# A change to a kernel

A Trainium2 kernel in Tile for eight cores. Each change is traced through the code before it is run; then its result is given, and at the end why.

## The inputs

From the reference program:

~~~python
kernel_name = 'mk_seq_preln_d1_jaxref_r8_c1e600'
_drawn_inputs = setup_float32
def setup_float32(seed: int=0):
    np.random.seed(seed)
    _w = jnp.asarray
    def _L0_attn_setup():
        import jax, jax.numpy as jnp
        import numpy as np
        import math
        N_HEADS = 16
        def _rope_tables(seq_len, head_dim):
            pos = jnp.arange(seq_len, dtype=jnp.float32)
            freqs = jnp.exp(jnp.arange(0, head_dim, 2, dtype=jnp.float32) * (-math.log(10000.0) / head_dim))
            angles = pos[:, None] * freqs[None, :]
            cos_emb = jnp.zeros((seq_len, head_dim), jnp.float32).at[:, 0::2].set(jnp.cos(angles))
            sin_emb = jnp.zeros((seq_len, head_dim), jnp.float32).at[:, 1::2].set(jnp.sin(angles))
            return (cos_emb, sin_emb)
        key = jax.random.key(0)
        ks = jax.random.split(key, 5)
        B, S, D = (2, 256, 128)
        scale = 1.0 / math.sqrt(D)
        return {'x': jax.random.normal(ks[0], (B, S, D), jnp.float32), 'Wq': jax.random.normal(ks[1], (D, D), jnp.float32) * scale, 'Wk': jax.random.normal(ks[2], (D, D), jnp.float32) * scale, 'Wv': jax.random.normal(ks[3], (D, D), jnp.float32) * scale, 'Wo': jax.random.normal(ks[4], (D, D), jnp.float32) * scale}
    _L0_attn_in = _L0_attn_setup()
    def _L0_ffn_setup():
        import jax, jax.numpy as jnp
        import numpy as np
        B, S, H, F, E = (4, 256, 128, 512, 8)
        key = jax.random.key(0)
        ks = jax.random.split(key, 8)
        s = 1.0 / np.sqrt(H)
        sf = 1.0 / np.sqrt(F)
        return {'x': jax.random.normal(ks[0], (B, S, H), jnp.float32), 'wr': jax.random.uniform(ks[1], (H, E), jnp.float32, -s, s), 'br': jax.random.uniform(ks[2], (E,), jnp.float32, -s, s), 'w1': jax.random.uniform(ks[3], (E, H, F), jnp.float32, -s, s), 'b1': jax.random.uniform(ks[4], (E, F), jnp.float32, -s, s), 'w2': jax.random.uniform(ks[5], (E, F, H), jnp.float32, -sf, sf), 'b2': jax.random.uniform(ks[6], (E, H), jnp.float32, -sf, sf)}
    _L0_ffn_in = _L0_ffn_setup()
    _d = {'L0_attn_x': _L0_attn_in['x'], 'L0_attn_Wq': _L0_attn_in['Wq'], 'L0_attn_Wk': _L0_attn_in['Wk'], 'L0_attn_Wv': _L0_attn_in['Wv'], 'L0_attn_Wo': _L0_attn_in['Wo'], 'L0_ffn_wr': _L0_ffn_in['wr'], 'L0_ffn_br': _L0_ffn_in['br'], 'L0_ffn_w1': _L0_ffn_in['w1'], 'L0_ffn_b1': _L0_ffn_in['b1'], 'L0_ffn_w2': _L0_ffn_in['w2'], 'L0_ffn_b2': _L0_ffn_in['b2']}
    _x0 = _d['L0_attn_x']
    _d['L0_attn_x'] = jax.random.normal(jax.random.fold_in(jax.random.key(0), 1), (4, 1024, 128), dtype=_x0.dtype)
    del _x0
    return _d
def setup_float32(seed=0):
    import zlib
    import numpy as np
    out = dict(_drawn_inputs(seed))
    spreads = {}
    factors = {'L0_ffn_b1': 3.119}
    for name, (base, spread) in spreads.items():
        noise = np.random.default_rng([zlib.crc32(name.encode()), seed]).standard_normal(out[name].shape)
        drawn = base * np.exp(spread * noise) if base else spread * noise
        out[name] = jnp.asarray(drawn.astype(out[name].dtype))
    for name, factor in factors.items():
        out[name] = (out[name] * factor).astype(out[name].dtype)
    return out
def setup_inputs():
    return {k: jnp.asarray(v).astype(jnp.bfloat16) for k, v in setup_float32(0).items()}
~~~

## The kernel

This version passes the check below.

~~~python
import math
import ml_dtypes
import numpy as np
import concourse.bass as bass
from concourse import mybir
DT = mybir.dt
A = mybir.AluOpType
AF = mybir.ActivationFunctionType
AX = mybir.AxisListType.X
ENG = mybir.EngineType
BF, F32, F16 = DT.bfloat16, DT.float32, DT.float16
S, D, H, HD, E, F = 1024, 128, 16, 8, 8, 512
EPS = 1e-5
NT = 4
P = "L0_attn_"
G = "L0_ffn_"
def input_shard_spec():
    return {P + "x": (("core_a", "core_b"), None, None)}
def _tables():
    pos = np.arange(S, dtype=np.float64)
    fr = np.exp(np.arange(0, HD, 2, dtype=np.float64) * (-math.log(10000.0) / HD))
    ang = pos[:, None] * fr[None, :]
    t = np.zeros((2, 128, 512), np.float64)
    for half in range(2):
        for q in range(NT):
            tok = half * 512 + np.arange(128) * NT + q
            cols = q * 128 + np.arange(128)
            for j in range(4):
                for i in range(4):
                    t[half, 32 * j + 2 * i, cols] = np.cos(ang[tok, i])
                    t[half, 32 * j + 2 * i + 1, cols] = -np.sin(ang[tok, i])
                t[half, 32 * j + 8, cols] = 1.0
    sel = np.zeros((128, 512), np.float32)
    for h in range(H):
        g, j = divmod(h, 4)
        for r in range(8):
            sel[h * 8 + 2 * (r // 2), g * 128 + 32 * j + r] = 1.0
    ident = np.eye(128, dtype=np.float32)
    cb = np.concatenate([sel, ident], 1).astype(ml_dtypes.bfloat16)
    bcol = np.zeros((128, 1), np.float32)
    for j in range(4):
        bcol[32 * j + 8] = 1.0
    iota = np.tile(np.arange(8, dtype=np.float32)[None], (128, 1))
    cf = np.concatenate([bcol, iota], 1).astype(np.float32)
    return t.astype(np.float16), cb, cf
def kernel(tc, ins, outs):
    nc = tc.nc
    tab_np, cb_np, cf_np = _tables()
    tab_d = nc.inline_tensor(tab_np, name="rope_tab")
    cb_d = nc.inline_tensor(cb_np, name="const_bf")
    cf_d = nc.inline_tensor(cf_np, name="const_f32")
    x_d = ins[P + "x"]
    out = outs[0]
    V = nc.vector
    kp = tc.sbuf_pool(name="keep", bufs=1)
    wp = tc.sbuf_pool(name="work", bufs=2)
    ep = tc.sbuf_pool(name="pexp", bufs=5)
    ppv = tc.psum_pool(name="ppv", bufs=1)
    pms = tc.psum_pool(name="pms", bufs=1)
    with kp as kp, wp as wp, ep as ep, ppv as ppv, pms as pms:
        with tc.manual_schedule(engines={ENG.PE, ENG.Activation, ENG.DVE, ENG.SP}):
            _body(tc, nc, ins, out, x_d, tab_d, cb_d, cf_d, kp, wp, ep, ppv, pms)
def _body(tc, nc, ins, out, x_d, tab_d, cb_d, cf_d, kp, wp, ep, ppv, pms):
    V, T, ACT, PL = nc.vector, nc.tensor, nc.scalar, nc.gpsimd
    psc_cm = tc.psum_pool(name="psc", bufs=2)
    psc = psc_cm.__enter__()
    def view(ap, shape, dt):
        ap = ap[: shape[0], :]
        if dt == BF:
            ap = ap.bitcast(BF)
        ap = ap[:, : int(np.prod(shape[1:]))]
        if len(shape) == 3:
            ap = ap.rearrange("p (a b) -> p a b", b=shape[2])
        return ap
    def ms(shape, dt=F32):
        return view(pms.tile([128, 512], F32, name="ms")[:], shape, dt)
    half = nc.sync.partition_id() % 2
    hs = [half, 1 - half]
    xo = [kp.tile([128, 4, 128], BF, name=f"xo{s}") for s in range(2)]
    tab = [kp.tile([128, 512], F16, name=f"tab{s}") for s in range(2)]
    cb = kp.tile([128, 640], BF, name="cb")
    cf = kp.tile([128, 9], F32, name="cf")
    wq = kp.tile([128, 128], BF, name="wq")
    wk = kp.tile([128, 128], BF, name="wk")
    wv = kp.tile([128, 128], BF, name="wv")
    wo_ = kp.tile([128, 128], BF, name="wo_")
    w1 = kp.tile([128, E, F], BF, name="w1")
    w2 = [kp.tile([128, E, 128], BF, name=f"w2_{c}") for c in range(4)]
    wr = kp.tile([128, E], BF, name="wr")
    br = kp.tile([1, E], BF, name="br")
    b1 = kp.tile([E, F], BF, name="b1")
    b2 = kp.tile([E, 128], BF, name="b2")
    xr = x_d[0].rearrange("(h p q) d -> h p q d", h=2, q=NT)
    sel, ident = cb[:, 0:512], cb[:, 512:640]
    bcol, iota8 = cf[:, 0:1], cf[:, 1:9]
    ACT.dma_start(out=wq[:], in_=ins[P + "Wq"][:, :])
    ACT.dma_start(out=cb[:], in_=cb_d[:, :])
    SP = nc.sync
    SP.dma_start(out=xo[0][:], in_=xr[bass.ds(hs[0], 1)].squeeze(0))
    SP.dma_start(out=wk[:], in_=ins[P + "Wk"][:, :])
    SP.dma_start(out=xo[1][:], in_=xr[bass.ds(hs[1], 1)].squeeze(0))
    SP.dma_start(out=tab[0][:], in_=tab_d[bass.ds(hs[0], 1)].squeeze(0))
    SP.dma_start(out=cf[:], in_=cf_d[:, :])
    SP.dma_start(out=wv[:], in_=ins[P + "Wv"][:, :])
    SP.dma_start(out=tab[1][:], in_=tab_d[bass.ds(hs[1], 1)].squeeze(0))
    SP.dma_start(out=wo_[:], in_=ins[P + "Wo"][:, :])
    SP.dma_start(out=wr[:], in_=ins[G + "wr"][:, :])
    SP.dma_start(out=br[:], in_=ins[G + "br"][:].unsqueeze(0))
    SP.dma_start(out=b1[:], in_=ins[G + "b1"][:, :])
    SP.dma_start(out=b2[:], in_=ins[G + "b2"][:, :])
    SP.dma_start(out=w1[:], in_=ins[G + "w1"][:, :, :].rearrange("e h f -> h e f"))
    w2r = ins[G + "w2"][:, :, :].rearrange("e (c f) h -> c f e h", c=4)
    for c in range(4):
        SP.dma_start(out=w2[c][:], in_=w2r[c])
    epsc = kp.tile([128, 1], F32, name="epsc")
    PL.memset(epsc[:], EPS)
    scr = kp.tile([128, 1], F32, name="scr")
    vsp = [kp.tile([128, 4, H, 9], BF, name=f"vsp{s}") for s in range(2)]
    PL.memset(vsp[0][:], 1.0)
    mhalf = kp.tile([128, 4], F32, name="mhalf")
    PL.memset(mhalf[:], -0.5)
    ones_b = kp.tile([1, 128], BF, name="ones_b")
    PL.memset(ones_b[:], 1.0)
    PL.memset(vsp[1][:], 1.0)
    xnT = [kp.tile([128, 4, 128], BF, name=f"xnT{s}") for s in range(2)]
    ksp = [[kp.tile([128, 512], BF, name=f"ksp{g}{s}") for s in range(2)] for g in range(4)]
    q0 = [kp.tile([128, 128], BF, name=f"q0{g}") for g in range(4)]
    qsp = [None] + [kp.tile([128, 4, 128], BF, name=f"qsp{b}") for b in range(1, 4)]
    wtq = kp.tile([128, 512], BF, name="wtq")
    wtk = kp.tile([128, 512], BF, name="wtk")
    wvT = kp.tile([128, 128], BF, name="wvT")
    woT = kp.tile([128, 128], BF, name="woT")
    ACT.activation(scr[:], epsc[:], AF.Sqrt)
    pw = psc.tile([128, 3, 512], F32, name="sc")
    T.matmul(pw[:, 0, :], lhsT=wq[:], rhs=sel, start=True, stop=True)
    ACT.activation(wtq[:], pw[:, 0, :], AF.Copy)
    pj = psc.tile([128, 3, 512], F32, name="sc")
    T.matmul(pj[:, 0, :], lhsT=wk[:], rhs=sel, start=True, stop=True)
    pre = ppv.tile([128, 512], F32, name="pv")
    def spin0(n, cols):
        for _ in range(n):
            T.matmul(pre[:, 0:cols], lhsT=ident, rhs=sel[:, 0:cols], start=True, stop=True)
    spin0(4, 512)
    class LN:
        pass
    ln = []
    for s in range(2):
        o = LN()
        o.st = kp.tile([128, 4, 6], F32, name=f"st{s}")
        o.m2, o.d2, o.v2, o.rs, o.ve = (kp.tile([128, 4], F32, name=f"{n}{s}") for n in ("m2", "d2", "v2", "rs", "ve"))
        o.xn = [kp.tile([128, 128], BF, name=f"xn{s}{q}") for q in range(4)]
        ln.append(o)
    def bnst(s):
        for q in range(4):
            V.bn_stats(ln[s].st[:, q, :], xo[s][:, q, :])
    def var(s):
        o = ln[s]
        V.tensor_tensor(o.d2[:], o.st[:, :, 1], o.st[:, :, 4], A.subtract)
        V.tensor_tensor(o.v2[:], o.st[:, :, 2], o.st[:, :, 5], A.add)
        V.tensor_tensor(o.d2[:], o.d2[:], o.d2[:], A.mult)
        V.scalar_tensor_tensor(o.v2[:], o.d2[:], 32.0, o.v2[:], A.mult, A.add)
    def mean(s):
        o = ln[s]
        V.tensor_tensor(o.m2[:], o.st[:, :, 1], o.st[:, :, 4], A.add)
        V.tensor_scalar(o.m2[:], o.m2[:], 0.5, None, A.mult)
    def norm(s, q):
        o = ln[s]
        V.tensor_scalar(o.xn[q][:], xo[s][:, q, :], o.m2[:, q : q + 1], o.rs[:, q : q + 1], A.subtract, A.mult)
    bnst(0)
    var(0)
    mean(0)
    ACT.activation(ln[0].ve[:], ln[0].v2[:], AF.Sqrt, scale=1.0 / 128, bias=epsc[:])
    ACT.activation(wtk[:], pj[:, 0, :], AF.Copy)
    ACT.activation(scr[:], epsc[:], AF.Exp)
    def bn1(q):
        V.bn_stats(ln[1].st[:, q, :], xo[1][:, q, :])
    bn1(0)
    V.reciprocal(ln[0].rs[:], ln[0].ve[:])
    pt = ms([128, 4, 128], BF)
    for q in range(4):
        norm(0, q)
        T.transpose(pt[:, q, :], ln[0].xn[q][:], ident)
        spin0(1 if q < 3 else 5, 128)
    bn1(1)
    bn1(2)
    bn1(3)
    V.tensor_copy(xnT[0][:], pt)
    var(1)
    V.tensor_scalar(ln[1].ve[:], ln[1].v2[:], 1.0 / 128, EPS, A.mult, A.add)
    PL.tensor_tensor(ln[1].rs[:], ln[1].ve[:], mhalf[:], A.pow)
    mean(1)
    def kproj(g, s, dst):
        T.matmul(
            dst,
            lhsT=wtk[:, g * 128 : g * 128 + 128],
            rhs=xnT[s][:].rearrange("p q t -> p (q t)"),
            start=True,
            stop=True,
        )
        V.scalar_tensor_tensor(ksp[g][s][:], dst, bcol, tab[s][:], A.add, A.mult)
    def qmm(b, g, dst):
        T.matmul(dst, lhsT=wtq[:, g * 128 : g * 128 + 128], rhs=xnT[0][:, b, :], start=True, stop=True)
    def qblock(b):
        dst = ms([128, 4, 128])
        for g in range(4):
            qmm(b, g, dst[:, g, :])
        V.tensor_tensor(
            qsp[b][:], dst, tab[0][:, b * 128 : b * 128 + 128].unsqueeze(1).to_broadcast([128, 4, 128]), A.mult
        )
    def vproj(s):
        pp = ms([128, 4, 128])
        for q in range(4):
            T.matmul(pp[:, q, :], lhsT=xnT[s][:, q, :], rhs=wvT[:], start=True, stop=True)
        V.tensor_copy(vsp[s][:, :, :, 0:8], pp.rearrange("p q (h r) -> p q h r", r=8))
    def q0rope(g):
        V.tensor_tensor(q0[g][:], pj[:, 2, g * 128 : g * 128 + 128], tab[0][:, 0:128], A.mult)
    def full_ppv():
        return ppv.tile([128, 512], F32, name="pv")
    qmm(0, 0, pj[:, 1, 0:128])
    V.tensor_tensor(q0[0][:], pj[:, 1, 0:128], tab[0][:, 0:128], A.mult)
    kproj(0, 0, pw[:, 0, :])
    for g in range(1, 4):
        qmm(0, g, pj[:, 2, g * 128 : g * 128 + 128])
    q0rope(1)
    kproj(1, 0, full_ppv()[:])
    T.matmul(pj[:, 0, 0:128], lhsT=wv[:], rhs=ident, start=True, stop=True)
    ACT.activation(wvT[:], pj[:, 0, 0:128], AF.Copy)
    for g in range(2, 4):
        q0rope(g)
    def start1():
        for q in range(4):
            norm(1, q)
        kproj(2, 0, ms([128, 512]))
    def start2():
        pt = view(full_ppv()[:], [128, 4, 128], BF)
        for q in range(4):
            T.transpose(pt[:, q, :], ln[1].xn[q][:], ident)
        vproj(0)
        V.tensor_copy(xnT[1][:], pt)
    def wo_t():
        pp = ms([128, 128])
        T.matmul(pp, lhsT=wo_[:], rhs=ident, start=True, stop=True)
        V.tensor_copy(woT[:], pp)
    def qb(b):
        return lambda: qblock(b)
    def kp_(g, s):
        return lambda: kproj(g, s, ms([128, 512]))
    chain = [
        ("M", 0, 1 if f is wo_t else 4, f)
        for f in (
            start1, start2, kp_(3, 0), kp_(0, 1), kp_(1, 1), lambda: vproj(1),
            kp_(2, 1), kp_(3, 1), qb(1), wo_t, qb(2), qb(3),
        )
    ]
    pvt = {}
    ctxq = [kp.tile([128, 128], BF, name=f"ctxq{b}") for b in range(4)]
    def qk(grp, warm=0):
        sc = psc.tile([128, 3, 512], F32, name="sc")
        for _ in range(warm):
            T.matmul(sc[:, 2, :], lhsT=ident, rhs=sel, start=True, stop=True)
        for a in range(4):
            for u, (b, g, m, j) in enumerate(grp):
                q = q0[g][32 * j : 32 * j + 32, :] if b == 0 else qsp[b][32 * j : 32 * j + 32, g, :]
                T.matmul(
                    sc[:, u, a * 128 : a * 128 + 128],
                    lhsT=ksp[g][m][32 * j : 32 * j + 32, a * 128 : a * 128 + 128],
                    rhs=q,
                    start=True,
                    stop=True,
                )
        n = len(grp)
        pe = ep.tile([128, 3, 512], BF, name="pe")
        ACT.activation(pe[:, :n, :], sc[:, :n, :], AF.Exp, scale=1.0 / math.sqrt(HD))
        return pe
    def normctx(b, h0, h1):
        n = h1 - h0
        rc = wp.tile([128, n, 1], F32, name="rc")
        V.reciprocal(rc[:], pvt[b][0][:, h0:h1, 8:9])
        V.tensor_tensor(
            ctxq[b][:, h0 * 8 : h1 * 8].rearrange("p (j r) -> p j r", r=8),
            pvt[b][0][:, h0:h1, 0:8],
            rc[:].to_broadcast([128, n, 8]),
            A.mult,
        )
    def two_runs(full, c0):
        step = 144 - c0
        return full[:, c0 : c0 + 2 * step].rearrange("p (a c) -> p a c", a=2)[:, :, 0:9]
    def pv(unit, pe, u):
        b, g, m, j = unit
        h = 4 * g + j
        first = b not in pvt
        if first:
            full = ppv.tile([128, 512], F32, name="pv")
            pvt[b] = full[:, 0:144].rearrange("p (h r) -> p h r", r=9), full
        for a in range(4):
            T.matmul(
                two_runs(pvt[b][1], 9 * h),
                lhsT=pe[:, u, a * 128 : a * 128 + 128],
                rhs=vsp[m][:, a, h, :].unsqueeze(1).to_broadcast([128, 2, 9]),
                start=first and a == 0,
                stop=m == 1 and a == 3,
                skip_group_check=True,
            )
    x1s = [kp.tile([128, 128], F32, name=f"x1_{b}") for b in range(4)]
    ohs = [kp.tile([128, E], F32, name=f"oh_{b}") for b in range(4)]
    ohTs = [kp.tile([E, 128], BF, name=f"ohT_{b}") for b in range(4)]
    hst = [kp.tile([128, 4, 128], F32, name=f"hst_{b}") for b in range(3)]
    hT = [[kp.tile([128, 2, 128], BF, name=f"hT_{b}{c}") for c in range(2)] for b in range(4)]
    ob = [kp.tile([128, n, 128], BF, name=f"ob{n}{i}") for i, n in enumerate((2, 1, 1))]
    env = {}
    def ctx_t(b, pt):
        T.matmul(pt, lhsT=ctxq[b][:], rhs=ident, start=True, stop=True)
        cT = wp.tile([128, 128], BF, name="cT")
        V.tensor_copy(cT[:], pt)
        env["cT", b] = cT
    def wo(b, py):
        T.matmul(py, lhsT=env["cT", b][:], rhs=woT[:], start=True, stop=True)
        x1 = x1s[b]
        V.tensor_tensor(x1[:], py, xo[0][:, b, :], A.add)
        st2 = wp.tile([128, 6], F32, name="st2")
        mv = wp.tile([128, 2], F32, name="mv")
        V.bn_stats(st2[:], x1[:])
        V.bn_aggr(mv[:], st2[:])
        ve = wp.tile([128, 1], F32, name="ve")
        V.tensor_scalar(ve[:], mv[:, 1:2], EPS, None, A.add)
        r2 = wp.tile([128, 1], F32, name="r2")
        PL.tensor_tensor(r2[:], ve[:], mhalf[:, 0:1], A.pow)
        env["ln", b] = mv, r2
    def ln_post(b):
        mv, r2 = env["ln", b]
        xn2 = wp.tile([128, 128], F32, name="xn2")
        V.tensor_scalar(xn2[:], x1s[b][:], mv[:, 0:1], r2[:], A.subtract, A.mult)
        hi = wp.tile([128, 128], BF, name="hi")
        V.tensor_copy(hi[:], xn2[:])
        lo = wp.tile([128, 128], BF, name="lo")
        V.tensor_tensor(lo[:], xn2[:], hi[:], A.subtract)
        env["hl", b] = hi, lo
    def x_t(b, px, st):
        for i in range(2):
            T.matmul(px[:, i, :], lhsT=env["hl", b][i][:], rhs=ident, start=st, stop=True, skip_group_check=True)
        xT = wp.tile([128, 2, 128], BF, name="xT")
        V.tensor_copy(xT[:], px)
        env["xT", b] = xT
    def router(b, pr, st):
        xT = env["xT", b]
        T.matmul(pr, lhsT=xT[:, 0, :], rhs=wr[:], start=st, stop=False, skip_group_check=True)
        T.matmul(pr, lhsT=xT[:, 1, :], rhs=wr[:], start=False, stop=False, skip_group_check=True)
        T.matmul(pr, lhsT=ones_b[:], rhs=br[:], start=False, stop=True, skip_group_check=True)
        m8 = wp.tile([128, 8], F32, name="m8")
        i8 = wp.tile([128, 8], DT.uint32, name="i8")
        lg = wp.tile([128, E], F32, name="lg")
        V.tensor_copy(lg[:], pr)
        V.max(m8[:], lg[:])
        V.max_index(i8[:], m8[:], lg[:])
        oh = wp.tile([128, E], BF, name="oh")
        V.tensor_scalar(oh[:], iota8, i8[:, 0:1], None, A.is_equal)
        PL.tensor_copy(ohs[b][:], oh[:])
        env["oh", b] = oh
    def oh_t(b, po):
        T.matmul(po, lhsT=env["oh", b][:], rhs=ident, start=True, stop=True)
        V.tensor_copy(ohTs[b][:], po)
    def xm_alloc(b):
        env["xm", b] = [wp.tile([128, 4, 128], BF, name=f"xm{i}") for i in range(2)]
        return env["xm", b]
    def xm_mul(b, i, mask):
        V.tensor_tensor(
            env["xm", b][i][:], mask, env["xT", b][:, 0, :].unsqueeze(1).to_broadcast([128, 4, 128]), A.mult
        )
    def f1mm(b, fc, e, dst):
        if e < E:
            T.matmul(
                dst,
                lhsT=w1[:, e, fc * 128 : fc * 128 + 128],
                rhs=env["xm", b][e // 4][:, e % 4, :],
                start=e == 0,
                stop=False,
            )
        else:
            T.matmul(dst, lhsT=b1[:, fc * 128 : fc * 128 + 128], rhs=ohTs[b][:], start=False, stop=True)
    def masks(b, pm):
        oh = env["oh", b]
        for e in range(E):
            T.transpose(pm[:, e, :], oh[:, e : e + 1].to_broadcast([128, 128]), ident)
        xm_alloc(b)
        for i in range(2):
            xm_mul(b, i, pm[:, 4 * i : 4 * i + 4, :])
    f1 = []
    free = [True]
    def f1_push(b):
        def part(c2, lo, hi):
            def go():
                if lo == 0:
                    env["ph"] = ms([128, 2, 128])
                for k in range(lo, hi):
                    f1mm(b, 2 * c2 + k // 9, k % 9, env["ph"][:, k // 9, :])
                if hi == 18:
                    V.tensor_copy(hst[b][:, 2 * c2 : 2 * c2 + 2, :], env["ph"])
            return go
        for c2 in range(2):
            f1.extend([(k == 2, part(c2, 6 * k, 6 * k + 6)) for k in range(3)])
    def spin(n):
        cur = pvt[max(pvt)][1] if pvt else None
        for _ in range(n):
            if cur is not None:
                T.matmul(
                    cur[:, 144:248], lhsT=ident, rhs=sel[:, 0:104], start=False, stop=False, skip_group_check=True
                )
    def masks_f1(b):
        masks(b, ms([128, 8, 128], BF))
    def oh_f1(b):
        oh_t(b, ms([E, 128]))
        f1_push(b)
    def ffn_chain(b):
        def reg(c0, c1):
            return pvt[b + 1][1][:, c0:c1]
        return [
            ("M", 1, 1, lambda: ctx_t(b, ms([128, 128]))),
            ("M", 1, 1, lambda: wo(b, ms([128, 128]))),
            ("N", 1, 0, lambda: ln_post(b)),
            ("P", 1, 2, lambda: x_t(b, reg(256, 512).rearrange("p (a t) -> p a t", a=2), False)),
            ("P", 1, 0, lambda: router(b, reg(248, 256), False)),
            ("M", 2, 8, lambda: masks_f1(b)),
            ("M", 1, 1, lambda: oh_f1(b)),
        ]
    units = []
    for b in range(4):
        if b == 0:
            order = [(g, m) for m in range(2) for g in range(4)]
        else:
            order = [(g, m) for g in range(4) for m in range(2)]
        units += [(b, g, m, j) for g, m in order for j in range(4)]
    groups = [units[i : i + 3] for i in range(0, len(units), 3)]
    tick = [0]
    def choose():
        tick[0] += 1
        did, n, fns = False, 0, []
        if chain:
            kind, delay, cost, fn = chain[0]
            if tick[0] >= env.get("last", 0) + delay and (kind != "M" or free[0]):
                chain.pop(0)
                fns.append(fn)
                env["last"] = tick[0]
                did = kind == "M"
                n = cost * 128
        if not did and f1:
            free[0], fn = f1.pop(0)
            fns.insert(0, fn)
            n += 683
        return n, fns
    def fill(want=880):
        n, fns = choose()
        spin(-(-(want - n) // 104))
        for fn in fns:
            fn()
    pes = [qk(groups[0])]
    fill()
    pes.append(qk(groups[1], 3))
    fill()
    todo = []
    for i, grp in enumerate(groups):
        if i + 2 < len(groups):
            pes.append(qk(groups[i + 2], 2 if i < 2 else 0))
        todo += [(unit, pes[i], u) for u, unit in enumerate(grp)]
        done = None
        while todo and done is None:
            unit, pe, u = todo.pop(0)
            pv(unit, pe, u)
            if unit[1:] == (3, 1, 3):
                done = unit[0]
        n, fns = choose()
        if i + 2 < len(groups):
            spin(-(-(880 - n) // 104))
        if done is not None:
            normctx(done, 0, 16)
            if done < 3:
                chain += ffn_chain(done)
                env["last"] = tick[0]
        for fn in fns:
            fn()
    print("left", len(f1), len(chain))
    while chain:
        fill(0)
    psc_cm.__exit__(None, None, None)
    with tc.psum_pool(name="pt", bufs=4) as ptl, tc.psum_pool(name="pch", bufs=2) as pch:
        _tail(locals())
def _tail(L):
    class O:
        pass
    o = O()
    o.__dict__.update(L)
    tc, nc, V, T, ACT, PL, SP = o.tc, o.nc, o.V, o.T, o.ACT, o.PL, o.SP
    env, kp, wp, ptl, hT, hst, ohTs, ohs, x1s, ob, w2, b2, ident = (
        o.env, o.kp, o.wp, o.ptl, o.hT, o.hst, o.ohTs, o.ohs, o.x1s, o.ob, o.w2, o.b2, o.ident
    )
    ms = o.ms
    def bank():
        return ptl.tile([128, 512], F32, name="t")[:]
    def cbank(shape, dt=F32):
        return o.view(o.pch.tile([128, 512], F32, name="c")[:], shape, dt)
    def gelu(b, c2, src):
        ACT.activation(hT[b][c2][:], src, AF.Gelu)
    for b in range(2):
        for c2 in range(2):
            gelu(b, c2, hst[b][:, 2 * c2 : 2 * c2 + 2, :])
    def ffn1(b):
        for c2 in range(2):
            ph = cbank([128, 2, 128])
            for c in range(2):
                for e in range(9):
                    o.f1mm(b, 2 * c2 + c, e, ph[:, c, :])
                    if e in (2, 5, 8):
                        yield
            gelu(b, c2, ph)
    pfs = {}
    def select(b, eh):
        pr = wp.tile([128, 4, 128], BF, name=f"prod{eh}")
        pfv = pfs[b][eh].rearrange("p (e h) -> p e h", e=4)
        if eh == 0:
            for e in range(4):
                ACT.activation(pr[:, e, :], pfv[:, e, :], AF.Copy, scale=ohs[b][:, e : e + 1])
        else:
            V.tensor_tensor(pr[:], pfv, ohs[b][:, 4:8].unsqueeze(2).to_broadcast([128, 4, 128]), A.mult)
        env["prod", b, eh] = pr
    def mm2(b):
        pfs[b] = [bank() for _ in range(2)]
        order = [(eh, c) for eh in range(2) for c in range(4)]
        if b == 3:
            order = [(0, 0), (0, 1), (1, 0), (1, 1), (0, 2), (0, 3), (1, 2), (1, 3)]
        for eh, c in order:
            T.matmul(
                pfs[b][eh],
                lhsT=hT[b][c // 2][:, c % 2, :],
                rhs=w2[c][:, 4 * eh : 4 * eh + 4, :].rearrange("p e h -> p (e h)"),
                start=c == 0,
                stop=c == 3,
            )
            if c == 3:
                select(b, eh)
            yield
    def acc2(b):
        po = o.ppv.tile([128, 512], F32, name="pv")[:, 0:128]
        prod = [env["prod", b, eh] for eh in range(2)]
        T.matmul(po, lhsT=ohTs[b][:], rhs=b2[:], start=True, stop=False)
        if b < 3:
            V.tensor_tensor(prod[0][:], prod[0][:], prod[1][:], A.add)
            prod = prod[:1]
        n = 4 * len(prod)
        for e in range(n):
            T.matmul(po, lhsT=ident, rhs=prod[e // 4][:, e % 4, :], start=False, stop=e == n - 1)
        V.tensor_tensor(ob[max(b - 1, 0)][:, b if b < 2 else 0, :], po, x1s[b][:], A.add)
        yield
    def bg():
        while o.f1:
            o.f1.pop(0)[1]()
            yield
        for c2 in range(2):
            gelu(2, c2, hst[2][:, 2 * c2 : 2 * c2 + 2, :])
        yield from mm2(0)
        yield from mm2(1)
        yield from acc2(0)
        yield from mm2(2)
        yield from acc2(1)
    w = bg()
    def more(n):
        for _ in range(n):
            next(w, None)
    more(2)
    o.ctx_t(3, cbank([128, 128]))
    more(2)
    o.wo(3, cbank([128, 128]))
    more(9)
    o.ln_post(3)
    more(1)
    o.x_t(3, cbank([128, 2, 128]), True)
    more(2)
    o.router(3, cbank([128, 8]), True)
    more(4)
    o.masks(3, ms([128, 8, 128], BF))
    more(3)
    o.oh_t(3, cbank([E, 128]))
    for _ in ffn1(3):
        pass
    more(100)
    dst = o.out[:, :, :].flatten().rearrange("(r p q) -> p r q", r=8, p=128)
    ev = [kp.tile([128, 8, n * 128], BF, name=f"ev{i}") for i, n in enumerate((2, 1, 1))]
    def exchange(i):
        n = (2, 1, 1)[i] * 128
        c0 = (0, 256, 384)[i]
        src = ob[i][:].rearrange("p t d -> p (t d)")
        with tc.collective(replica_groups=[list(range(8))], shared_outs=[ev[i][:]], sems=1) as cc:
            (recv,) = cc.sems
            inc = cc.remote_dma_broadcast_einops(ev[i][:], src, remote_sem=recv, repeat="R p f -> S p R f")
            cc.wait_inc(recv, inc if isinstance(inc, int) else 16, acquire=[ev[i][:]])
        SP.dma_start(out=dst[:, :, c0 : c0 + n], in_=ev[i][:])
    exchange(0)
    m3 = mm2(3)
    for _ in range(4):
        next(m3)
    for _ in acc2(2):
        pass
    exchange(1)
    for _ in m3:
        pass
    for _ in acc2(3):
        pass
    exchange(2)
~~~

## The check

Each version is built for the chip and then run in the instruction-level simulator with its race detector on. The run must end, and the outputs must be finite and agree with the reference within bounds. A version can fail by a data race, a semaphore race, a deadlock, NaN or inf, wrong values, a read of memory that it has not written, or a refusal by the build. The simulator fills memory that was never written with NaN and refuses most reads of bytes that still belong to an earlier tile. Tile gives a tile its slot at its first write; tiles of one tag take their slots in the order in which the code first writes them, while other ready work may be reordered; a deadlock over slots is found when the kernel is built. The race detector takes semaphore waits and drains, with what follows from them, as order. Queue order serves between TensorE's matmuls and transposes, except in the row-tile case below; on another engine it does not order a compute instruction's write after an earlier compute instruction's read, whatever the distance. It also counts as data races, when nothing orders them, two engines on one PSUM bank and 32-partition quadrant, reads included; two matmuls from different row tiles of one tiling mode into one bank and quadrant; and two Pool instructions in which different Q7 cores both read or both write the same 16 partitions, the cores being counted from each operand's start partition. A wait on an engine's compute instruction covers its earlier compute instructions. Most reads of SBUF or PSUM bytes last written under another tensor's name are refused, padding included.

## Change 1, to the kernel above

~~~diff
--- before.py
+++ after.py
@@ -9,6 +9,7 @@
 AX = mybir.AxisListType.X
 ENG = mybir.EngineType
 BF, F32, F16 = DT.bfloat16, DT.float32, DT.float16
+LIMIT = 60.0
 S, D, H, HD, E, F = 1024, 128, 16, 8, 8, 512
 EPS = 1e-5
 NT = 4
@@ -245,16 +246,96 @@
         return lambda: qblock(b)
     def kp_(g, s):
         return lambda: kproj(g, s, ms([128, 512]))
+    wtg = kp.tile([128, 2, 64], BF, name="wtg")
+    def guard(s):
+        if s == 0:
+            for i, w in enumerate((wtq, wtk)):
+                PL.tensor_copy(
+                    wtg[:, i, :].rearrange("p (h r) -> p h r", r=4),
+                    w[:].rearrange("p (h r) -> p h r", r=32)[:, :, 0:8:2],
+                )
+        dst = ms([128, 512])
+        T.matmul(
+            dst,
+            lhsT=wtg[:].rearrange("p a b -> p (a b)"),
+            rhs=xnT[s][:].rearrange("p q t -> p (q t)"),
+            start=True,
+            stop=True,
+        )
+        V.tensor_reduce(gmax[:, s : s + 1], dst, axis=AX, op=A.max, apply_absolute_value=True)
+    def flag():
+        gm = kp.tile([128, 1], BF, name="gm")
+        gr = kp.tile([1, 128], F32, name="gr")
+        gp = kp.tile([1, 64], F32, name="gp")
+        gb = kp.tile([1, 16], F32, name="gb")
+        g1 = kp.tile([1, 1], F32, name="g1")
+        V.tensor_tensor(gm[:], gmax[:, 0:1], gmax[:, 1:2], A.max)
+        row = ms([1, 128])
+        T.matmul(row, lhsT=gm[:], rhs=ident, start=True, stop=True)
+        V.tensor_copy(gr[:], row)
+        V.tensor_tensor(gp[:], gr[:, 0:64], gr[:, 64:128], A.mult)
+        V.reduce_sum(gb[:], gp[:].rearrange("p (h r) -> p h r", r=4), axis=AX)
+        V.reduce_max(g1[:], gb[:], axis=AX)
+        V.tensor_scalar(unsafe[:], g1[:], LIMIT * math.sqrt(HD), None, A.is_gt)
+    def slow(nlast):
+        nm = len(groups) - nlast
+        V.memset(spread[:], 0.0)
+        for b in range(4):
+            for g in range(4):
+                qa = q0[g][:] if b == 0 else qsp[b][:, g, :]
+                for j in range(4):
+                    r = slice(32 * j, 32 * j + 32)
+                    sc = psc.tile([128, 3, 512], F32, name="sc")
+                    for m in range(2):
+                        T.matmul(sc[:, m, :], lhsT=qa[r, :], rhs=ksp[g][m][r, :], start=True, stop=True)
+                    mx = wp.tile([128, 1], F32, name="mx")
+                    V.reduce_max(mx[:], sc[:, 0:2, :].rearrange("p a b -> p (a b)"), axis=AX)
+                    c = g * 128 + 32 * j + 8
+                    V.tensor_scalar(spread[:, c : c + 1], mx[:], -1.0, None, A.mult)
+                pm = ms([128, 128])
+                T.matmul(pm, lhsT=spread[:, g * 128 : g * 128 + 128], rhs=ident, start=True, stop=True)
+                V.tensor_tensor(qa, qa, pm, A.add)
+        bank = pvt[3]
+        for b in range(4):
+            pvt[b] = bank
+        seen = set()
+        redo = [list(l) for l in f1_done]
+        for i in range(nm):
+            pe = qk(groups[i], pe=pslow[i % 2])
+            for u, unit in enumerate(groups[i]):
+                b = unit[0]
+                pv(unit, pe, u, first=b not in seen)
+                seen.add(b)
+                if unit[1:] == (3, 1, 3):
+                    normctx(b, 0, 16)
+                    steps = [
+                        lambda: ctx_t(b, ms([128, 128])),
+                        lambda: wo(b, ms([128, 128])),
+                        lambda: ln_post(b),
+                        lambda: x_t(b, ms([128, 2, 128]), True),
+                        lambda: router(b, ms([128, E]), True),
+                        lambda: masks(b, ms([128, 8, 128], BF)),
+                        lambda: oh_t(b, ms([E, 128])),
+                    ]
+                    for fn in steps[: len(steps) - (len(chain) if b == 2 else 0)] + redo[b]:
+                        fn()
+        for i in range(nm, len(groups)):
+            qk(groups[i], pe=pes[i])
     chain = [
         ("M", 0, 1 if f is wo_t else 4, f)
         for f in (
             start1, start2, kp_(3, 0), kp_(0, 1), kp_(1, 1), lambda: vproj(1),
             kp_(2, 1), kp_(3, 1), qb(1), wo_t, qb(2), qb(3),
+            lambda: guard(0), lambda: guard(1), flag,
         )
     ]
+    gmax = kp.tile([128, 2], F32, name="gmax")
+    unsafe = kp.tile([1, 1], DT.int32, name="unsafe")
+    spread = kp.tile([128, 512], BF, name="spread")
+    pslow = [kp.tile([128, 3, 512], BF, name=f"pslow{i}") for i in range(2)]
     pvt = {}
     ctxq = [kp.tile([128, 128], BF, name=f"ctxq{b}") for b in range(4)]
-    def qk(grp, warm=0):
+    def qk(grp, warm=0, pe=None):
         sc = psc.tile([128, 3, 512], F32, name="sc")
         for _ in range(warm):
             T.matmul(sc[:, 2, :], lhsT=ident, rhs=sel, start=True, stop=True)
@@ -269,7 +350,8 @@
                     stop=True,
                 )
         n = len(grp)
-        pe = ep.tile([128, 3, 512], BF, name="pe")
+        if pe is None:
+            pe = ep.tile([128, 3, 512], BF, name="pe")
         ACT.activation(pe[:, :n, :], sc[:, :n, :], AF.Exp, scale=1.0 / math.sqrt(HD))
         return pe
     def normctx(b, h0, h1):
@@ -285,11 +367,11 @@
     def two_runs(full, c0):
         step = 144 - c0
         return full[:, c0 : c0 + 2 * step].rearrange("p (a c) -> p a c", a=2)[:, :, 0:9]
-    def pv(unit, pe, u):
+    def pv(unit, pe, u, first=None):
         b, g, m, j = unit
         h = 4 * g + j
-        first = b not in pvt
-        if first:
+        if first is None and b not in pvt:
+            first = True
             full = ppv.tile([128, 512], F32, name="pv")
             pvt[b] = full[:, 0:144].rearrange("p (h r) -> p h r", r=9), full
         for a in range(4):
@@ -297,7 +379,7 @@
                 two_runs(pvt[b][1], 9 * h),
                 lhsT=pe[:, u, a * 128 : a * 128 + 128],
                 rhs=vsp[m][:, a, h, :].unsqueeze(1).to_broadcast([128, 2, 9]),
-                start=first and a == 0,
+                start=bool(first) and a == 0,
                 stop=m == 1 and a == 3,
                 skip_group_check=True,
             )
@@ -308,37 +390,41 @@
     hT = [[kp.tile([128, 2, 128], BF, name=f"hT_{b}{c}") for c in range(2)] for b in range(4)]
     ob = [kp.tile([128, n, 128], BF, name=f"ob{n}{i}") for i, n in enumerate((2, 1, 1))]
     env = {}
+    def held(name, b, shape, dt):
+        if (name, b) not in env:
+            env[name, b] = kp.tile(shape, dt, name=f"{name}_{b}")
+        return env[name, b]
     def ctx_t(b, pt):
         T.matmul(pt, lhsT=ctxq[b][:], rhs=ident, start=True, stop=True)
-        cT = wp.tile([128, 128], BF, name="cT")
+        cT = held("cT", b, [128, 128], BF)
         V.tensor_copy(cT[:], pt)
         env["cT", b] = cT
     def wo(b, py):
         T.matmul(py, lhsT=env["cT", b][:], rhs=woT[:], start=True, stop=True)
         x1 = x1s[b]
         V.tensor_tensor(x1[:], py, xo[0][:, b, :], A.add)
-        st2 = wp.tile([128, 6], F32, name="st2")
-        mv = wp.tile([128, 2], F32, name="mv")
+        st2 = held("st2", b, [128, 6], F32)
+        mv = held("mv", b, [128, 2], F32)
         V.bn_stats(st2[:], x1[:])
         V.bn_aggr(mv[:], st2[:])
-        ve = wp.tile([128, 1], F32, name="ve")
+        ve = held("ve", b, [128, 1], F32)
         V.tensor_scalar(ve[:], mv[:, 1:2], EPS, None, A.add)
-        r2 = wp.tile([128, 1], F32, name="r2")
+        r2 = held("r2", b, [128, 1], F32)
         PL.tensor_tensor(r2[:], ve[:], mhalf[:, 0:1], A.pow)
         env["ln", b] = mv, r2
     def ln_post(b):
         mv, r2 = env["ln", b]
-        xn2 = wp.tile([128, 128], F32, name="xn2")
+        xn2 = held("xn2", b, [128, 128], F32)
         V.tensor_scalar(xn2[:], x1s[b][:], mv[:, 0:1], r2[:], A.subtract, A.mult)
-        hi = wp.tile([128, 128], BF, name="hi")
+        hi = held("hi", b, [128, 128], BF)
         V.tensor_copy(hi[:], xn2[:])
-        lo = wp.tile([128, 128], BF, name="lo")
+        lo = held("lo", b, [128, 128], BF)
         V.tensor_tensor(lo[:], xn2[:], hi[:], A.subtract)
         env["hl", b] = hi, lo
     def x_t(b, px, st):
         for i in range(2):
             T.matmul(px[:, i, :], lhsT=env["hl", b][i][:], rhs=ident, start=st, stop=True, skip_group_check=True)
-        xT = wp.tile([128, 2, 128], BF, name="xT")
+        xT = held("xT", b, [128, 2, 128], BF)
         V.tensor_copy(xT[:], px)
         env["xT", b] = xT
     def router(b, pr, st):
@@ -346,22 +432,21 @@
         T.matmul(pr, lhsT=xT[:, 0, :], rhs=wr[:], start=st, stop=False, skip_group_check=True)
         T.matmul(pr, lhsT=xT[:, 1, :], rhs=wr[:], start=False, stop=False, skip_group_check=True)
         T.matmul(pr, lhsT=ones_b[:], rhs=br[:], start=False, stop=True, skip_group_check=True)
-        m8 = wp.tile([128, 8], F32, name="m8")
-        i8 = wp.tile([128, 8], DT.uint32, name="i8")
-        lg = wp.tile([128, E], F32, name="lg")
+        m8 = held("m8", b, [128, 8], F32)
+        i8 = held("i8", b, [128, 8], DT.uint32)
+        lg = held("lg", b, [128, E], F32)
         V.tensor_copy(lg[:], pr)
         V.max(m8[:], lg[:])
         V.max_index(i8[:], m8[:], lg[:])
-        oh = wp.tile([128, E], BF, name="oh")
+        oh = held("oh", b, [128, E], BF)
         V.tensor_scalar(oh[:], iota8, i8[:, 0:1], None, A.is_equal)
         PL.tensor_copy(ohs[b][:], oh[:])
         env["oh", b] = oh
     def oh_t(b, po):
         T.matmul(po, lhsT=env["oh", b][:], rhs=ident, start=True, stop=True)
         V.tensor_copy(ohTs[b][:], po)
-    def xm_alloc(b):
-        env["xm", b] = [wp.tile([128, 4, 128], BF, name=f"xm{i}") for i in range(2)]
-        return env["xm", b]
+    for b in range(4):
+        env["xm", b] = [kp.tile([128, 4, 128], BF, name=f"xm{b}{i}") for i in range(2)]
     def xm_mul(b, i, mask):
         V.tensor_tensor(
             env["xm", b][i][:], mask, env["xT", b][:, 0, :].unsqueeze(1).to_broadcast([128, 4, 128]), A.mult
@@ -381,14 +466,15 @@
         oh = env["oh", b]
         for e in range(E):
             T.transpose(pm[:, e, :], oh[:, e : e + 1].to_broadcast([128, 128]), ident)
-        xm_alloc(b)
         for i in range(2):
             xm_mul(b, i, pm[:, 4 * i : 4 * i + 4, :])
     f1 = []
+    f1_done = [[], [], []]
     free = [True]
     def f1_push(b):
         def part(c2, lo, hi):
             def go():
+                f1_done[b].append(go)
                 if lo == 0:
                     env["ph"] = ms([128, 2, 128])
                 for k in range(lo, hi):
@@ -458,6 +544,13 @@
     fill()
     todo = []
     for i, grp in enumerate(groups):
+        if i == len(groups) - 2:
+            while not free[0]:
+                fill(0)
+            assert not todo
+            reg = nc.values_load(unsafe[0:1, 0:1], engines=[ENG.PE, ENG.Activation, ENG.DVE, ENG.Pool], min_val=0, max_val=1)
+            with tc.If(reg != 0):
+                slow(2)
         if i + 2 < len(groups):
             pes.append(qk(groups[i + 2], 2 if i < 2 else 0))
         todo += [(unit, pes[i], u) for u, unit in enumerate(grp)]
@@ -477,7 +570,6 @@
                 env["last"] = tick[0]
         for fn in fns:
             fn()
-    print("left", len(f1), len(chain))
     while chain:
         fill(0)
     psc_cm.__exit__(None, None, None)
~~~

### Trace

1. The hunks, in order.
 - `LIMIT = 60.0`, a constant.
 - New `wtg`, `guard`, `flag` and `slow`. `guard` and `flag` use the one-bank tag "ms". `slow` uses "sc" (2 slots of 3 banks), "ms", a new work tag "mx", `spread` and `pslow`.
 - `chain` grows from 12 to 15 entries. `gmax`, `unsafe`, `spread`, `pslow` are added to the keep pool.
 - `qk` takes an optional `pe`; `pv` takes an optional `first`.
 - `held(name, b, ...)` makes keep-pool tiles named `f"{name}_{b}"`, replacing work-pool tiles cT, st2, mv, ve, r2, xn2, hi, lo, xT, m8, i8, lg, oh.
 - `xm_alloc` goes; eight `xm{b}{i}` tiles are made up front.
 - `f1_done` records the FFN parts run.
 - At i == len(groups) - 2, a register load of `unsafe` and a `tc.If` around `slow(2)`. The print goes.

2. `pv`. On the main path `first` is None. If b is new it becomes True and a bank is made; otherwise `bool(None)` is False. That matches the old `first and a == 0`. In `slow`, `pvt[b] = bank` is set for all b, so no bank is made there, and `first=b not in seen` gives one start per block. This is equivalent on the main path.

3. Does the longer chain disturb the schedule? 128 units make 43 groups, the last of 2. Two fills come first, so group i runs at tick i + 3. Unit 31 lies in group 10, tick 13, where guard(1) and flag remain. They run at ticks 14 and 15, then block 0: ctx_t 16, wo 17, ln_post 18, x_t 19, router 20, masks 22, oh 23. Router runs at i = 17, before block 1 ends at i = 21 (unit 63), so its region of `pvt[1]` is still live. Block 1 runs ctx_t at 27 after three f1 parts, router at 31, masks 33, oh 34. Block 2 ends at i = 31, tick 34; ctx_t 35, router 39, the f1 parts of block 1 at 37 to 42, masks 43.

4. State at i = 41. `free[0]` is True after the sixth part, `chain` holds only `oh_f1(2)`, and `todo` was emptied at i = 40 (units 120 to 122), so the assertion holds. `slow` skips exactly one step for b == 2, the one still in `chain`. `redo[2]` is empty and `pvt[3]` exists since unit 96 (group 32). After the branch `oh_f1(2)` runs at tick 44 and one f1 part at 45; the other five drain in `bg()` before `masks(3)` takes "ms". Consistent.

5. New operands. `w[:]...[:, :, 0:8:2]` is [128,16,4], as is the `wtg` view, both in SBUF, so Pool may copy. In `guard` the output is 512 fp32, one bank. `flag` multiplies a [128,1] column by ident into [1,128]; both DVE halves then lie on partition 0. `unsafe` is one int32, written by `V.tensor_scalar(unsafe[:], ...)` at tick 15, before the load. With projections of spread near 1, four products of maxima near 4 give about 64 to 80, under 60·√8 ≈ 170, so the branch is expected not to be taken. How the branch is lowered is not printed. Keep-pool growth is a few tens of KiB at most in a pool far from full; no space question.

6. Do the `held` names meet existing names in the keep pool? First, what decides the tag: `pw`, `pj` and `sc` are different variables, all `name="sc"` in a pool with bufs=2. Three separate tags of two 3-bank slots would need 18 banks, while ppv and pms leave 6 of 8. So the `name` sets the tag, and equal names share the `bufs` slots; the keep pool has bufs=1.

7. The list. `cT_b`, `st2_b`, `mv_b`, `r2_b`, `xn2_b`, `hi_b`, `lo_b`, `xT_b`, `m8_b`, `i8_b`, `lg_b`: no earlier keep tile has these. `ve_b` differs from the old `ve0`, `ve1`. `xm00` onward are new. That leaves `oh_b`. Existing: `ohs = [kp.tile([128, E], F32, name=f"oh_{b}") for b in range(4)]`. New: `oh = held("oh", b, [128, E], BF)`, giving `kp.tile(shape, dt, name="oh_0")` for b = 0. Both are tag "oh_0" in one pool with one slot. Before the change, oh was a work-pool tile, so the names never met.

8. Consequence in `router(0, ...)`, tick 20. `ohs[0]` was requested earlier but has not been written, so it holds no slot. First write: `V.tensor_scalar(oh[:], iota8, i8[:, 0:1], None, A.is_equal)`; oh takes the only slot. Next: `PL.tensor_copy(ohs[b][:], oh[:])`, the first write of `ohs[0]`, which needs that slot. The slot frees only when oh is released, after all its accesses. One of those is this very copy's read of oh; others are the transposes in `masks` and the matmul in `oh_t`. So the copy waits for a release that depends on the copy itself.

9. Could another order escape it? Oh must be written before the copy that reads it, so Pool being free to reorder changes nothing. Could a second slot exist? `kp = tc.sbuf_pool(name="keep", bufs=1)` says no. Differing shape or dtype does not help either, since a tag's slots are sized to its largest tile. The cycle does not depend on the branch: the router call at tick 20 is on the main path. The same cycle stands for `oh_1` to `oh_3`.

10. Weighing. The rewritten schedule, `pv` and the guard arithmetic hold on the printed lines. The collision of "oh_{b}" is certain on every order, and slot cycles are found at build, before any value or race could appear. The forecast is a deadlock over the single "oh_0" slot, reported while the kernel is built.

Verdict before the run: it deadlocks (chance of passing: 4 in 100).

### Result

The version deadlocked.

~~~text
concourse.bass_interp.DeadlockException: Deadlock detected!
Tile oh_0_290 (needed by I-1062, InstTensorCopy from kernel.py::443) is waiting for a slot of tag 'oh_0' (without tag= or offset=, a tile's tag is its name) of pool 'keep' (bufs=1); all of that tag's slots are held by oh_0_1060.
Tile oh_1_291 (needed by I-1497, InstTensorCopy from kernel.py::443) is waiting for a slot of tag 'oh_1' (without tag= or offset=, a tile's tag is its name) of pool 'keep' (bufs=1); all of that tag's slots are held by oh_1_1495.
Tile oh_2_292 (needed by I-1825, InstTensorCopy from kernel.py::443) is waiting for a slot of tag 'oh_2' (without tag= or offset=, a tile's tag is its name) of pool 'keep' (bufs=1); all of that tag's slots are held by oh_2_1823.
If the tiles on a line above must be live at the same time, raise bufs= for their tag or give some of them another tag.
Core 0, ins I-1980, BassTileConditionalBlock from kernel.py::552 deadlocked waiting for instruction I-1062, InstTensorCopy from kernel.py::443 to complete in instruction I-1980
Core 0, ins I-1980, BassTileConditionalBlock from kernel.py::552 deadlocked waiting for instruction I-1497, InstTensorCopy from kernel.py::443 to complete in instruction I-1980
Core 0, ins I-3710, InstMatmult from kernel.py::378 deadlocked waiting for instruction I-3699, InstActivation from kernel.py::355 to complete in instruction I-3710
Core 0, ins I-3710, InstMatmult from kernel.py::378 deadlocked waiting for instruction I-3413, InstReciprocal from kernel.py::360 to complete in instruction I-3710
Core 0, ins I-3710, InstMatmult from kernel.py::378 deadlocked waiting for instruction I-3414, InstTensorTensor from kernel.py::361 to complete in instruction I-3710
Core 0, ins I-3710, InstMatmult from kernel.py::378 deadlocked waiting for instruction I-3499, InstMatmult from kernel.py::378 to start in instruction I-3710
[cut]
~~~

## Trying a fix

Steps 7 and 8 found it. The message's oh_0_1060 is the `held("oh", b, ...)` tile, oh_0_290 is `ohs[0]`, and I-1062 is the `PL.tensor_copy` between them. The lines for oh_1 and oh_2 repeat it. A separate tag repairs it; renaming the new tile suffices.

~~~diff
--- before.py
+++ after.py
@@ -439,5 +439,5 @@
         V.max(m8[:], lg[:])
         V.max_index(i8[:], m8[:], lg[:])
-        oh = held("oh", b, [128, E], BF)
+        oh = held("ohw", b, [128, E], BF)
         V.tensor_scalar(oh[:], iota8, i8[:, 0:1], None, A.is_equal)
         PL.tensor_copy(ohs[b][:], oh[:])
~~~

The bf16 tile becomes `ohw_0` to `ohw_3`, names no other keep tile has, while `ohs` keeps `oh_0` to `oh_3`, so the copy's source and destination have separate slots. `env["oh", b]` is still set at the end of `router`, so `masks` and `oh_t` read the right tile. The cost is 64 bytes of data per partition before padding. The remaining risk is a fault hidden in the `tc.If`, its register load or the branch body, none of which has run yet. Chance of passing: 80 in 100.

The patched version passed the check.

The run confirms the cause: with the bf16 tile under its own name, the program builds and passes; it was not run on a chip. The patch cures the fault for the check and adds no order. A separate tag is not the only repair: as the message says, more slots for the shared tag would also let both tiles be live. It gives up only a little keep-pool space and no part of the change. The result does not show whether the branch around `slow(2)` was taken, so its values may be untested.

## Why change 1 failed

The rule comes from the message: without tag= or offset=, a tile's tag is its name. Where that tag has one slot, as here in a pool with `bufs=1`, two tiles of one name therefore share it, and an instruction cannot read one of them while first writing the other. The `ohs` line also stands in the original kernel; there `oh` came from the work pool, under its own tag, and the two names never met.

On a chip. The build stops while the instructions are being ordered, so no program exists and nothing reaches a chip.

The trace in hindsight. Step 8 decided it, on the tag identity set out in steps 6 and 7. The tick counts recompute: router of block 0 at tick 20, `masks_f1(2)` at 43, `oh_f1(2)` at 44. Step 6's inference that the name sets the tag is confirmed by the message. The `oh_3` case in step 9 follows from the code, but no printed line shows it. Step 5 rested on an estimate of the projection peaks and on a branch lowering that is not printed. The failing run tests neither. The pass of the patched version shows that the load and the conditional block build, but not which way the branch went.

To carry over. When tiles move from one pool to another under generated names, list every name already used in the target pool. With bufs=1, an equal name is one slot, and an instruction that reads one such tile while first writing the other can never get it.
